# A change to a kernel

A Trainium2 kernel in raw Bass. Each change is traced through the code before it is run; then its result is given, and at the end why.

## The inputs

The reference program's inputs, by name, type and shape:

~~~text
x: float32 [16, 64, 128]
ctx_1024: float32 [16, 64, 128]
mask_BxS2_ik0: int32 [16, 64]
L0_xattn_w_q: float32 [128, 128]
L0_xattn_w_kv: float32 [128, 256]
L0_xattn_w_proj: float32 [128, 128]
L0_xattn_b_proj: float32 [128]
L0_xattn_g_x: float32 [128]
L0_xattn_b_x: float32 [128]
L0_xattn_g_kv: float32 [128]
L0_xattn_b_kv: float32 [128]
L0_ffn_Wq: float32 [16, 128, 64]
L0_ffn_Wk: float32 [16, 128, 64]
L0_ffn_Wv: float32 [16, 8, 128, 64]
L0_ffn_Wo: float32 [16, 8, 64, 128]
L0_ffn_Wsel_v: float32 [16, 8, 128]
L0_ffn_Wsel_o: float32 [16, 8, 128]
L0_ffn_ln1_g: float32 [128]
L0_ffn_ln1_b: float32 [128]
L0_ffn_ln2_g: float32 [128]
L0_ffn_ln2_b: float32 [128]
L0_ffn_W1: float32 [128, 512]
L0_ffn_b1: float32 [512]
L0_ffn_W2: float32 [512, 128]
L0_ffn_b2: float32 [128]
~~~

## The kernel

This version passes the check below. Parts that the changes do not touch are left out, as marked.

~~~python
from contextlib import ExitStack
import numpy as np
import concourse.bass as bass
from concourse import mybir
F32 = mybir.dt.float32
F32R = mybir.dt.float32r
BF16 = mybir.dt.bfloat16
I32 = mybir.dt.int32
ALU = mybir.AluOpType
ACT = mybir.ActivationFunctionType
AX_X = mybir.AxisListType.X
P = 128
BATCH, SEQ, DIM = 16, 64, 128
TILES = BATCH * SEQ // P
XH, XD = 16, 8
H, HD, E = 16, 64, 8
HP = H // 2
# ... lines 18 to 24 left out
SPLITS = 3
# ... lines 26 to 28 left out
C_ID, C_BLK, C_COS, C_SIN, C_RANK, C_END = 0, 128, 132, 164, 196, 204
C_COLS, C_ROWS = C_END, C_END + 16
C_ALL = C_ROWS + 3 * DIM
def constants():
    c = np.zeros((P, C_END), np.float32)
    c[:, C_ID:C_ID + P] = np.eye(P)
    own = np.arange(P)[:, None] // XD % 4 == np.arange(4)[None]
    c[:, C_BLK:C_BLK + 4] = own * np.float32(XD ** -0.5)
    inv = 10000.0 ** (-np.arange(HALF_ROT, dtype=np.float32) / HALF_ROT)
    angle = (np.arange(P) % SEQ).astype(np.float32)[:, None] * inv[None].astype(np.float32)
# ... lines 39 to 42 left out
    row = np.arange(P)
    sel = np.zeros((P, 2, E, P), np.float32)
    for pair in range(2):
        for e in range(E):
            for half in range(2):
                rows = (row // 32 == 2 * pair + half) & (row % 32 < 8 * SPLITS) & (row % 8 == e)
                sel[rows, pair, e, half * HD:(half + 1) * HD] = 1
# ... lines 50 to 59 left out
    def __init__(self, sem, per, first=0):
        self.sem, self.per, self.first = sem, per, first
    def at(self, i, k=None):
        return i * self.per + (self.per if k is None else k) + self.first
class QuarterCount:
    def __init__(self, shared, last, per):
        self.shared, self.last, self.per = shared, last, per
    def of(self, n):
        return self.last if n == QUARTERS - 1 else self.shared
    def at(self, n, k=None):
        before = 0 if n == QUARTERS - 1 else n * self.per
        return self.of(n), before + (self.per if k is None else k)
class Room:
    def __init__(self, hat, nT, kT, v, qd, p, mx, att, rc, o, oT, X, X0, X1):
        self.hat, self.nT, self.kT, self.v, self.qd, self.p, self.mx = hat, nT, kT, v, qd, p, mx
        self.att, self.rc, self.o, self.oT, self.X, self.X0, self.X1 = att, rc, o, oT, X, X0, X1
def layout(inputs, const):
# ... lines 77 to 83 left out
    cols[:, 8:12] = ff["b1"].reshape(4, P).T
    rows = [np.broadcast_to(a["L0_" + n], (P, DIM)) for n in ("xattn_b_proj", "ffn_ln2_g", "ffn_ln2_b")]
    out = {
# ... lines 87 to 89 left out
        "Wv": ff["Wv"].transpose(2, 0, 1, 3).reshape(P, H, E * HD),
        "Wo": ff["Wo"].reshape(HP, 2, E, HD, DIM).transpose(1, 3, 0, 2, 4).reshape(P, H, E * HD),
        "Wsel": np.concatenate([ff[n].reshape(H * E, DIM).T for n in ("Wsel_v", "Wsel_o")], 1),
        "W1": ff["W1"], "W2": ff["W2"].reshape(4, P, DIM).transpose(1, 0, 2),
        "params": np.concatenate([const, cols] + rows, 1),
    }
    return {n: np.ascontiguousarray(t) for n, t in out.items()}
def build(nc, x, ctx_in, mask, w_x, Wq, Wk, Wv, Wo, Wsel, W1, W2, const_params, const_sel, const_fill, const_idb,
          out):
    st = ExitStack()
    with st:
        def sb(name, shape, dt=F32):
            return st.enter_context(nc.sbuf_tensor(name, shape, dt))
        def sem(name, per=1, first=0):
            return Count(st.enter_context(nc.semaphore(name)), per, first)
        def quarter_sem(name, per=1):
            shared, last = (st.enter_context(nc.semaphore(name + end)) for end in ("", "_last"))
            return QuarterCount(shared, last, per)
        params = sb("params", [P, C_ALL])
        cst = params[:, 0:C_END]
        ident = cst[:, C_ID:C_ID + P]
# ... lines 111 to 118 left out
        Wq_sb = sb("Wq_sb", [P, H, HD])
        Wk_sb = sb("Wk_sb", [P, H, HD])
# ... lines 121 to 125 left out
        rows = params[:, C_ROWS:C_ROWS + 3 * DIM].rearrange("p (a d) -> p a d", a=3)
# ... lines 127 to 134 left out
        oT_all = sb("oT_all", [P, HP, TILES * P])
# ... lines 136 to 145 left out
        x_v = sb("x_v", [P, XH, XD + 1])
        x_qd = sb("x_qd", [P, 2, 2, 2, SEQ])
        x_p = sb("x_p", [P, XH, SEQ])
        x_mx = sb("x_mx", [P, XH])
        x_att = sb("x_att", [P, XH, SEQ])
        late_w = sb("late_w", [P, 16, P])
        x_rc = sb("x_rc", [P, XH])
        x_o = sb("x_o", [P, XH, XD])
        x_oT = sb("x_oT", [P, P])
        f_bn = sb("f_bn", [P, 6])
        f_mv = sb("f_mv", [P, 2])
        f_ve = sb("f_ve", [P, 3])
        x2_s = sb("x2_s", [P, DIM])
        gate_next = sb("gate_next", [P, 2, H, E])
        srcT = sb("srcT", [P, 2, P])
        srcT_hi = sb("srcT_hi", [P, 2, P], F32R)
        srcT_lo = sb("srcT_lo", [P, 2, P], F32R)
        sg = sb("sg", [P, 2 * H, E])
        lg_e = sb("lg_e", [P, 2 * H, E])
        top = sb("top", [P, 2, 2 * H])
        eq = sb("eq", [P, 2 * H, E])
        oh1 = sb("oh1", [P, 2 * H, E])
        oh2 = sb("oh2", [P, 2 * H, E])
        l2 = lg_e
        kk = sb("kk", [P, 2 * H])
        gate = sb("gate", [P, 2, 2, H, E])
        go3 = sb("go3", [P, QUADS, 4, 4, E], BF16)
        go_n = sb("go_n", [P, H, E])
# ... lines 174 to 180 stand in the diff
        tail_mv = sb("tail_mv", [P, 2, QUARTERS, QT, 2])
        tail_ve = sb("tail_ve", [P, 2, QUARTERS, 2, QT])
        with ExitStack() as phase_1:
            def sb_1(name, shape, dt=F32):
                return phase_1.enter_context(nc.sbuf_tensor(name, shape, dt))
            wv_hi = sb_1("wv_hi", [P, H, E * HD], F32R)
            wv_lo = sb_1("wv_lo", [P, H, E * HD], F32R)
            qk = sb_1("qk", [P, 2 * H, HD])
            kT = sb_1("kT", [P, HP, P])
            p_f = sb_1("p_f", [P, H, SEQ])
        with ExitStack() as arrival:
            big_w = arrival.enter_context(nc.sbuf_tensor("big_w", [P, H, E * HD], F32))
        wo_lo = sb("wo_lo", [P, H, E * HD], F32R)
        wo_hi = sb("wo_hi", [P, H, E * HD], F32R)
        g_hi = sb("g_hi", [P, 4, HTOK], F32R)
# ... lines 196 to 202 stand in the diff
        W1_sb = late_w[:, 8:12, :].rearrange("p h s -> p (h s)")
        W2_sb = late_w[:, 12:16, :]
        ps = st.enter_context(nc.psum_tensor("ps", [P, 8, 512], F32))
        Y = [ps[:, 0, :], ps[:, 1, :]]
        A = ps[:, 2:4, :].rearrange("p a b -> p (a b)")
        T = ps[:, 4:6, :].rearrange("p a b -> p (a b)")
        X = ps[:, 6:8, :].rearrange("p a b -> p (a b)")
        X0, X1 = ps[:, 6, :], ps[:, 7, :]
        room = Room(hat=x_hat, nT=x_nT, kT=x_kT, v=x_v, qd=x_qd, p=x_p, mx=x_mx, att=x_att, rc=x_rc,
                    o=x_o, oT=x_oT, X=X, X0=X0, X1=X1)
        spare = qk[:].rearrange("p h n -> p (h n)")
        beside_room = Room(
            hat=spare[:, 0:2 * P].rearrange("p (a d) -> p a d", a=2),
# ... lines 216 to 222 stand in the diff
        go_quads = go_n[:].rearrange("p (q h) e -> p q h e", q=QUADS)
        def go_part(k):
# ... lines 225 to 233 stand in the diff
            return beside_room if isinstance(j, int) and j == 1 else room
        loads = {n: sem("ld_" + n) for n in
                 ["sel", "x", "ctx", "mask", "vec", "xw", "qk", "wsel", "ff", "idb"]}
        ld_wv = [sem(f"ld_wv{k}") for k in range(H // 2)]
        ld_wo = [sem(f"ld_wo{k}") for k in range(HP)]
        wv_rounded, wv_split, wv_split_dve = sem("wv_rounded"), sem("wv_split"), sem("wv_split_dve")
        set_dve, set_pool = sem("set_dve"), sem("set_pool")
        HEAD_TILES = 2
        xs_bn, xs_mv, xs_r, xs_hat = sem("xs_bn"), sem("xs_mv"), sem("xs_r", 9), sem("xs_hat", 2)
        xs_tp, xs_n, xs_proj = sem("xs_tp"), sem("xs_n", 2), sem("xs_proj")
        xs_qk, xs_sa, xs_s = sem("xs_qk", 3), sem("xs_sa"), sem("xs_s")
        xs_mx, xs_e, xs_pt = sem("xs_mx"), sem("xs_e"), sem("xs_pt")
        xs_att, xs_pv, xs_rc, xs_o = sem("xs_att"), sem("xs_pv"), sem("xs_rc"), sem("xs_o")
        xs_ot, xs_otc, xs_pj, xs_x2 = sem("xs_ot"), sem("xs_otc"), sem("xs_pj"), sem("xs_x2")
        xs_b, xs_keep = sem("xs_b"), sem("xs_keep")
        fs_bn, fs_mv, fs_r, fs_src = sem("fs_bn"), sem("fs_mv"), sem("fs_r", 4), sem("fs_src")
        g_tp, g_srcT, g_g, g_lg, g_top = sem("g_tp"), sem("g_srcT"), sem("g_g"), sem("g_lg"), sem("g_top", 11)
        g_one, g_sig, g_gate = sem("g_one"), sem("g_sig"), sem("g_gate", 2)
        f_srcT, f_gate, f_q, f_k, f_qkev = sem("f_srcT"), sem("f_gate"), sem("f_q"), sem("f_k"), sem("f_qkev", 2)
        f_low = sem("f_low")
        f_go, f_gt, f_got, f_rot = sem("f_go", 5), sem("f_gt"), sem("f_got"), sem("f_rot", 4)
# ... lines 255 to 262 stand in the diff
        ORDER = (0, 3, 4, 1, 5, 6, 2, 7)
        PER_PAIR = E - DIRECT
        SPLIT_STEPS = HP * PER_PAIR
        LATE = 2
        VEC_LOADS, FF_LOADS = 2, 2
        p_res, p_bc, p_gm, p_main = sem("p_res"), sem("p_bc", STEPS), sem("p_gm", STEPS), sem("p_main", STEPS)
        wo_rounded, wo_split, p_hi = sem("wo_rounded"), sem("wo_split"), sem("p_hi", SPLIT_STEPS)
        p_lo, p_low = sem("p_lo", SPLIT_STEPS), sem("p_low", SPLIT_STEPS)
        WO_PIECES = H // 2
        TAIL_SHIFT = 31
        AHEAD = 4
        def early_tails(s, at, tail):
            for n in range(2):
                if s - TAIL_SHIFT * n in at:
                    tail(n, at.index(s - TAIL_SHIFT * n))
        def late_tails(steps, tail):
            for k in range(steps):
                tail(QUARTERS - 2, k)
                tail(QUARTERS - 1, k)
        def direct(s):
            return ORDER[s % E] < DIRECT
        def splits(s):
            return sum(not direct(t) for t in range(s + 1))
        t_acc, t_rt, t_bn, t_mv = [quarter_sem(*a) for a in (("t_acc",), ("t_rt",), ("t_bn", QT), ("t_mv", QT))]
        t_r, t_z, t_zt, t_y1 = [quarter_sem(*a) for a in (("t_r", 2), ("t_z", QT), ("t_zt",), ("t_y1",))]
        t_h, t_relu, t_o = [quarter_sem(*a) for a in (("t_h", 4), ("t_relu", 4), ("t_o",))]
        t_z2, t_z2t, u_bn = [quarter_sem(*a) for a in (("t_z2",), ("t_z2t",), ("u_bn", QT))]
# ... lines 290 to 292 left out
        def first(i):
            return isinstance(i, int) and i == 0
# ... lines 295 to 300 left out
        acc = [ps[:, 0, :], ps[:, 5, :]]
        BC = [ps[:, 1, :], ps[:, 6, :], ps[:, 7, :]]
        def tail_banks(n):
            a, h0, h1 = (1, 6, 7) if n == QUARTERS - 1 else (4, 2, 3)
            return ps[:, a, 0:QTOK], [ps[:, h0, 0:QTOK], ps[:, h1, 0:QTOK]]
        def columns(n):
            return slice(n % 2 * QTOK, (n % 2 + 1) * QTOK)
        att_flat, qT_flat = att[:, :, :].rearrange("p h s -> p (h s)"), q_T[:].rearrange("p k s -> p (k s)")
# ... lines 309 to 311 left out
        z_t = x_p[:, 0:8, :].rearrange("p h s -> p (h s)")
        z2_t = x_qd[:].rearrange("p b a h s -> p (b a h s)").rearrange("p (t d) -> p t d", t=HT)
        @block.sync
        def _(sp):
# ... lines 316 to 332 left out
            for k in range(HP):
                sp.wait_ge(f_y.sem, f_y.at(TILES - 1, 2 * k + 2))
                sp.dma_start(big_w[:, 2 * k:2 * k + 2, :], Wo[:, 2 * k:2 * k + 2, :]).then_inc(ld_wo[k].sem, 16)
            for n in range(QUARTERS):
                sp.wait_ge(*u_out.at(n))
                tiles = slice(n * QT, (n + 1) * QT)
# ... lines 339 to 342 left out
        def _(pe):
            def x_transpose(j):
                r = at_room(j)
                pe.wait_ge(xs_hat.sem, xs_hat.at(j))
                pe.transpose(r.X0[:, 0:P], r.hat[:, 0, :], ident)
                pe.transpose(r.X0[:, P:2 * P], r.hat[:, 1, :], ident).then_inc(xs_tp.sem, 1)
# ... lines 349 to 355 left out
            def x_scores(j, half):
# ... lines 357 to 361 left out
                def eight_heads(g0, g1):
                    for k in range(4):
                        pair, b = k // 2, k % 2
                        for g in (g0, g1):
                            at = SEQ * (2 * (2 * g + pair) + b)
                            mm = pe.matmul(r.X[:, at:at + SEQ],
                                           r.qd[32 * g:32 * g + 32, b, pair].rearrange("p h s -> p (h s)"),
                                           r.kT[32 * g:32 * g + 32, SEQ * b:SEQ * b + SEQ], start=False,
                                           stop=(g % 2 == 1 and k == 3), skip_group_check=True)
                    return mm
                if half == 0:
# ... lines 373 to 381 left out
            def x_ptrans(j):
                r = at_room(j)
                pe.wait_ge(xs_e.sem, xs_e.at(j))
                for k in range(8):
                    mm = pe.transpose(r.X[:, P * k:P * k + P], r.p[:, 2 * k:2 * k + 2, :].rearrange(
                        "p h s -> p (h s)"), ident)
                mm.then_inc(xs_pt.sem, 1)
            def x_values(j, half):
                r = at_room(j)
                if half == 0:
                    pe.wait_ge(xs_att.sem, xs_att.at(j))
                for k in range(XH // 2 * half, XH // 2 * (half + 1)):
                    for b in range(2):
                        h = (k + XH // 2 * b) % XH
                        rows = slice(SEQ * b, SEQ * b + SEQ)
                        mm = pe.matmul(x_o_bank(r, h)[rows, (XD + 1) * (h % 8):(XD + 1) * (h % 8 + 1)],
                                       r.att[rows, h, :], r.v[rows, h, :], start=True, stop=True)
                if half == 1:
                    mm.then_inc(xs_pv.sem, 1)
            def x_otrans(j):
                r = at_room(j)
                pe.wait_ge(xs_o.sem, xs_o.at(j))
                pe.transpose(r.X1[:, 0:P], r.o[:, :, :].rearrange("p h d -> p (h d)"), ident).then_inc(xs_ot.sem, 1)
# ... lines 405 to 408 left out
            def g_transpose(g):
                pe.wait_ge(fs_src.sem, fs_src.at(g))
                pe.transpose(X1[:, 3 * P:4 * P], src_all[:, g, :], ident).then_inc(g_tp.sem, 1)
# ... lines 412 to 414 left out
            def f_project(i, half):
                w, dst, done = ((Wq_sb, T, f_q), (Wk_sb, A, f_k))[half]
                pe.wait_ge(g_srcT.sem, g_srcT.at(i))
                if i > 0 and half == 0:
                    pe.wait_ge(f_att.sem, f_att.at(i, 0))
                if i > 0 and half == 1:
                    pe.wait_ge(f_e.sem, f_e.at(i, 0))
                for c in range(2):
                    mm = pe.matmul(dst[:, 512 * c:512 * c + 512], srcT[:, i % 2],
                                   w[:, 8 * c:8 * c + 8, :].rearrange("p h s -> p (h s)"), start=True, stop=True)
                mm.then_inc(done.sem, 1)
            def f_value(i, h):
                if h < 2 and not first(i):
                    pe.wait_ge(f_vg.sem, f_vg.at(i, h - 1))
                if h >= 2:
                    pe.wait_ge(f_vg.sem, f_vg.at(i, h - 1))
                if h == 0:
                    pe.wait_ge(f_low.sem, f_low.at(i))
                    if first(i):
                        pe.wait_ge(xs_x2.sem, xs_x2.at(1))
                        pe.wait_ge(wv_split.sem, 3)
                        pe.wait_ge(wv_split_dve.sem, 5)
                hi, lo = srcT_hi[:, i % 2], srcT_lo[:, i % 2]
                pe.matmul(Y[h % 2], hi, wv_hi[:, h, :], start=True, stop=False)
                pe.matmul(Y[h % 2], hi, wv_lo[:, h, :], start=False, stop=False)
                pe.matmul(Y[h % 2], lo, wv_hi[:, h, :], start=False, stop=True).then_inc(f_y.sem, 1)
            def f_turn(i, half, dst, done):
                added = (f_raq, f_rak)[half]
                pe.wait_ge(added.sem, added.at(i))
                for k in range(8):
                    mm = pe.transpose(dst[:, P * k:P * k + P],
                                      qk[:, H * half + 2 * k:H * half + 2 * k + 2, :].rearrange(
                                          "p h s -> p (h s)"), ident)
# ... lines 448 to 454 stand in the diff
                if not first(i):
                    pe.wait_ge(f_otev.sem, f_otev.at(i, 0))
                f_turn(i, 1, T, f_kt)
            def f_scores(i, half):
                if half == 0:
                    pe.wait_ge(f_qb.sem, f_qb.at(i))
                    pe.wait_ge(f_kb.sem, f_kb.at(i))
                for n in range(HP * half, HP * (half + 1)):
                    for a in range(2):
                        k, b = (n + HP * a) % H // 2, n % 2
                        rows, at = slice(HD * a, HD * a + HD), SEQ * (2 * k + b)
                        mm = pe.matmul(A[rows, at:at + SEQ], q_T[rows, k, SEQ * b:SEQ * b + SEQ],
                                       kT[rows, k, SEQ * b:SEQ * b + SEQ], start=True, stop=True)
                if half == 1:
                    mm.then_inc(f_s.sem, 1)
            def f_ptrans(i):
                pe.wait_ge(f_e.sem, f_e.at(i))
                if i > 0:
                    pe.wait_ge(f_got.sem, f_got.at(i - 1))
                for k in range(8):
                    mm = pe.transpose(T[:, P * k:P * k + P], p_f[:, 2 * k:2 * k + 2, :].rearrange(
                        "p h s -> p (h s)"), ident)
                mm.then_inc(f_pt.sem, 1)
            def d_gtrans(i):
                pe.wait_ge(f_go.sem, f_go.at(i))
# ... lines 480 to 486 stand in the diff
                mm.then_inc(f_gt.sem, 1)
            def d_values(i, half):
                if half == 0:
                    pe.wait_ge(f_att.sem, f_att.at(i))
# ... lines 491 to 511 stand in the diff
                if i > 0:
                    f_project(i, 0)
                    f_project(i, 1)
                if x is not None:
                    x_transpose(x)
                f_value(i, 2)
                f_value(i, 3)
                if x is not None:
                    x_project(x)
                if g is not None:
                    g_transpose(g)
# ... lines 523 to 528 stand in the diff
                f_value(i, 5)
                if x is not None:
# ... lines 531 to 538 stand in the diff
                f_value(i, 8)
                f_value(i, 9)
                f_scores(i, 0)
                f_scores(i, 1)
                f_value(i, 10)
                f_value(i, 11)
                if d is not None:
                    d_gtrans(d)
                if x is not None:
                    x_ptrans(x)
                f_value(i, 12)
                f_value(i, 13)
                if x is not None:
                    x_values(x, 0)
                    x_values(x, 1)
                f_value(i, 14)
                if x is not None:
                    x_otrans(x)
                f_value(i, 15)
                f_ptrans(i)
                if x is not None:
                    x_out(x)
            pe.wait_ge(loads["vec"].sem, 16 * VEC_LOADS)
            pe.wait_ge(loads["xw"].sem, 16)
            x_transpose(0)
            x_transpose(1)
            x_project(0)
            x_project(1)
# ... lines 567 to 616 left out
            def experts(hf, beside):
                pe.wait_ge(p_res.sem, p_res.at(hf))
                for t in range(HT):
                    pe.matmul(acc[hf][:, P * t:P * t + P], z2_t[:, t, :], ident, start=(t == 0), stop=False,
# ... lines 621 to 634 left out
            def turn_back(src, ready, n, done):
                pe.wait_ge(*ready.at(n))
                for t in range(QT):
                    mm = pe.transpose(tail_banks(n)[0][:, P * t:P * t + P], src[:, P * t:P * t + P], ident)
                mm.then_inc(done.of(n), 1)
# ... lines 640 to 645 left out
            def tail_last(n):
                turn_back(z2T[:, columns(n)], t_z2, n, t_z2t)
            def tail_hidden(n, k):
                if k == 0:
                    pe.wait_ge(*t_y1.at(n))
                if k >= 2:
                    pe.wait_ge(*t_relu.at(n, k - 1))
                pe.matmul(tail_banks(n)[1][k % 2], W1_sb[:, P * k:P * k + P], y1T[:, columns(n)], start=True,
                          stop=True).then_inc(t_h.of(n), 1)
            def tail_second(n, k):
                pe.wait_ge(*t_relu.at(n, k + 1))
                mm = pe.matmul(tail_banks(n)[0], W2_sb[:, k, :], hT[k][:, columns(n)], start=(k == 0), stop=(k == 3))
                if k == 3:
                    mm.then_inc(t_o.of(n), 1)
            def tail(n, k):
                if k == 0:
                    tail_rows(n)
                elif k == 1:
                    tail_columns(n)
                elif k < 6:
                    tail_hidden(n, k - 2)
                elif k < 10:
                    tail_second(n, k - 6)
                else:
                    tail_last(n)
            def first_half(s):
                if s == 0:
# ... lines 673 to 680 stand in the diff
            pe.wait_ge(f_got.sem, f_got.at(last - 1))
            pe.wait_ge(loads["sel"].sem, 16)
            experts(0, first_half)
            pe.wait_ge(loads["ff"].sem, 16 * FF_LOADS)
            pe.wait_ge(f_otev.sem, f_otev.at(last))
            pe.wait_ge(f_got.sem, f_got.at(last))
            experts(1, lambda s: early_tails(s, (1, 7, 14, 15, 16, 17, 18, 19, 20, 21, 24), tail))
            late_tails(11, tail)
        @block.scalar
        def _(act):
            def x_norm(j):
                r = at_room(j)
                act.wait_ge(xs_tp.sem, xs_tp.at(j))
                act.activation(r.nT[:, 0, :], r.X0[:, 0:P], ACT.Identity, bias=COL["b_x"],
                               scale=COL["g_x"]).then_inc(xs_n.sem, 1)
                act.activation(r.nT[:, 1, :], r.X0[:, P:2 * P], ACT.Identity, bias=COL["b_kv"],
                               scale=COL["g_kv"]).then_inc(xs_n.sem, 1)
            def x_exp(j):
                r = at_room(j)
                act.wait_ge(xs_mx.sem, xs_mx.at(j))
                for h in range(XH):
                    e = act.activation(r.p[:, h, :], r.X[:, SEQ * h:SEQ * h + SEQ], ACT.Exp, bias=r.mx[:, h:h + 1])
                e.then_inc(xs_e.sem, 1)
            def x_keep(j):
                act.wait_ge(xs_x2.sem, xs_x2.at(j))
                act.activation(x2_all[:, j, :], x2_s[:], ACT.Copy).then_inc(xs_keep.sem, 1)
            def x_center(j):
# ... lines 708 to 711 left out
                for k, t in ((0, x_all), (1, c_all)):
                    act.activation(r.hat[:, k, :], t[:, j, :], ACT.Identity, bias=x_nb[:, k, j:j + 1],
                                   scale=x_r[:, k, j:j + 1]).then_inc(xs_hat.sem, 1)
            def x_src(j):
                act.wait_ge(fs_r.sem, fs_r.at(j))
                act.activation(src_all[:, j, :], x2_s[:], ACT.Identity, bias=f_ve[:, 2:3],
                               scale=f_ve[:, 1:2]).then_inc(fs_src.sem, 1)
            def x_att_copy(j):
                r = at_room(j)
                act.wait_ge(xs_pt.sem, xs_pt.at(j))
                act.activation(r.att[:].rearrange("p h s -> p (h s)"), r.X, ACT.Copy).then_inc(xs_att.sem, 1)
            def x_ot_copy(j):
                r = at_room(j)
                act.wait_ge(xs_ot.sem, xs_ot.at(j))
                act.activation(r.oT[:], r.X1[:, 0:P], ACT.Copy).then_inc(xs_otc.sem, 1)
            def g_src(g):
# ... lines 728 to 730 left out
                act.activation(srcT[:, g % 2], X1[:, 3 * P:4 * P], ACT.Copy).then_inc(g_srcT.sem, 1)
            def g_src_hi(g):
                act.wait_ge(g_srcT.sem, g_srcT.at(g))
                act.activation(srcT_hi[:, g % 2], srcT[:, g % 2], ACT.Copy).then_inc(f_srcT.sem, 1)
            def g_logit(g):
                act.wait_ge(g_g.sem, g_g.at(g))
                act.activation(lg_e[:].rearrange("p h e -> p (h e)"), X1[:, P:3 * P], ACT.Exp,
                               scale=-1.0).then_inc(g_lg.sem, 1)
            def g_plus_one(g):
                act.wait_ge(g_lg.sem, g_lg.at(g))
                act.activation(lg_e[:], lg_e[:], ACT.Copy, bias=1.0).then_inc(g_one.sem, 1)
            def f_take_gates(i):
                act.wait_ge(g_gate.sem, g_gate.at(i))
                if not first(i):
                    act.wait_ge(f_vg.sem, f_vg.at(i, 0))
                if i >= 2:
                    act.wait_ge(f_go.sem, f_go.at(i - 2))
                act.activation(gate[:, i % 2], gate_next[:], ACT.Copy).then_inc(f_gate.sem, 1)
            def f_q_out(i):
                act.wait_ge(f_q.sem, f_q.at(i))
                act.activation(qk[:, 0:H, NROT:HD], proj(0)[:, :, NROT:HD], ACT.Copy).then_inc(f_qkev.sem, 1)
            def f_k_out(i):
                act.wait_ge(f_k.sem, f_k.at(i))
                act.activation(qk[:, H:2 * H, NROT:HD], proj(1)[:, :, NROT:HD], ACT.Copy).then_inc(f_qkev.sem, 1)
            def f_q_copy(i):
                act.wait_ge(f_qt.sem, f_qt.at(i))
                act.activation(q_T[:].rearrange("p k s -> p (k s)"), A, ACT.Copy,
                               scale=float(HD) ** -0.5).then_inc(f_qb.sem, 1)
            def f_k_copy(i):
                act.wait_ge(f_kt.sem, f_kt.at(i))
                act.activation(kT[:].rearrange("p k s -> p (k s)"), T, ACT.Copy).then_inc(f_kb.sem, 1)
# ... lines 762 to 778 stand in the diff
                    act.wait_ge(f_gt.sem, f_gt.at(i, 0))
                act.activation(go_part(0), go_quads, ACT.Copy).then_inc(f_go.sem, 1)
            def d_go_mid(i):
                act.wait_ge(f_go.sem, f_go.at(i, 3))
                act.activation(go_part(1), go_quads, ACT.Copy).then_inc(f_go.sem, 1)
            def d_gt_copy(i):
                act.wait_ge(f_gt.sem, f_gt.at(i))
# ... lines 786 to 792 stand in the diff
                act.wait_ge(ld_wo[k].sem, 16)
                act.activation(wo_part[0][:, k, DIRECT:E, :], wo_now[:, k, DIRECT:E, :], ACT.Copy).then_inc(
                    wo_rounded.sem, 1)
            def tile(i, d, g, x):
                if g is not None and i > 0:
                    x_keep(g)
                if i > 0:
                    f_q_out(i)
                    f_k_out(i)
                if x is not None:
                    x_norm(x)
                if x is not None and x + 1 < TILES:
                    x_center(x + 1)
                if i == TILES - 1:
                    round_wo(0)
                if g is not None and i > 0:
                    x_src(g)
                if g is not None:
                    g_src(g)
                    g_logit(g)
# ... lines 813 to 826 stand in the diff
                    x_exp(x)
                if d is not None:
                    d_gt_copy(d)
                if x is not None:
                    x_att_copy(x)
                f_exps(i)
                if x is not None:
                    x_ot_copy(x)
                f_att_copy(i)
                if g is not None:
                    f_take_gates(g)
            act.wait_ge(set_pool.sem, 1)
            act.activation(warm_up[:], powers[:, 0:1], ACT.Exp)
            act.wait_ge(loads["vec"].sem, 16 * VEC_LOADS)
            def round_wv(lo, hi):
                for k in range(lo, hi):
                    act.wait_ge(ld_wv[k].sem, 16)
                    act.activation(wv_hi[:, 2 * k:2 * k + 2, :], wv_raw[:, 2 * k:2 * k + 2, :],
                                   ACT.Copy).then_inc(wv_rounded.sem, 1)
            x_center(0)
            x_center(1)
            x_norm(0)
            x_norm(1)
            x_exp(0)
            x_att_copy(0)
            round_wv(0, 2)
            x_exp(1)
# ... lines 854 to 875 left out
            tile(TILES - 1, TILES - 2, None, None)
            round_wo(2)
            round_wo(3)
            def experts(hf, beside):
                for s in range(STEPS):
                    if not direct(s):
                        q = splits(s) - 1
                        act.wait_ge(p_gm.sem, p_gm.at(hf, s + 1))
                        if hf == 1 or q >= 4:
                            act.wait_ge(p_low.sem, p_low.at(hf, q - 3))
                        act.activation(g_hi[:, q % 4, :], g_ring[s % RING], ACT.Copy).then_inc(p_hi.sem, 1)
                    beside(s)
            def tail_take(n):
                act.wait_ge(p_low.sem, p_low.at(n // 2))
                act.activation(r1T[:, columns(n)], acc[n // 2][:, columns(n)], ACT.Copy).then_inc(t_acc.of(n), 1)
            def tail_gain(n):
                act.wait_ge(*t_zt.at(n))
                act.activation(y1T[:, columns(n)], tail_banks(n)[0], ACT.Identity, bias=COL["ln1_b"],
                               scale=COL["ln1_g"]).then_inc(t_y1.of(n), 1)
            def tail_relu(n, k):
                act.wait_ge(*t_h.at(n, k + 1))
                act.activation(hT[k][:, columns(n)], tail_banks(n)[1][k % 2], ACT.Relu,
                               bias=b1_sb[:, k:k + 1]).then_inc(t_relu.of(n), 1)
            def tail(n, k):
                if k == 0:
                    tail_gain(n)
                else:
# ... lines 903 to 915 stand in the diff
                    round_wo(4 + (8, 16, 21, 28).index(s))
            experts(0, first_half)
            act.wait_ge(loads["ff"].sem, 16 * FF_LOADS)
            tail_take(0)
            tail_take(1)
            experts(1, lambda s: early_tails(s, (13, 16, 17, 18, 19), tail))
            tail_take(2)
            tail_take(3)
            late_tails(5, tail)
        @block.vector
        def _(dve):
            def x_stats(lo, hi):
                for j in range(lo, hi):
                    dve.bn_stats(x_bn[:, 0, j, :], x_all[:, j, :]).then_inc(xs_bn.sem, 1)
                    dve.bn_stats(x_bn[:, 1, j, :], c_all[:, j, :]).then_inc(xs_bn.sem, 1)
                dve.wait_ge(xs_bn.sem, 2 * hi)
                for j in range(lo, hi):
                    for k in range(2):
                        dve.bn_aggr(x_mv[:, k, j, :], x_bn[:, k, j, :]).then_inc(xs_mv.sem, 1)
            def x_bias(j):
                if not first(j):
                    dve.wait_ge(fs_src.sem, fs_src.at(j, 0))
                    dve.wait_ge(xs_keep.sem, xs_keep.at(j, 0))
                dve.tensor_tensor(x2_s[:], x_all[:, j, :], rows[:, 0, :], ALU.add).then_inc(xs_b.sem, 1)
            def x_blocks(j):
                r = at_room(j)
                dve.wait_ge(xs_proj.sem, xs_proj.at(j))
                q = r.X0[:, 2 * P:3 * P].rearrange("p (b o s) -> p b o s", b=2, o=1)
                dve.tensor_tensor(r.qd[:].rearrange("p b a h s -> p b (a h) s"), q.broadcast_to([P, 2, 4, SEQ]),
                                  head_block.rearrange("p (o h q) -> p o h q", o=1, q=1).broadcast_to([P, 2, 4, SEQ]),
                                  ALU.mult).then_inc(xs_qk.sem, 1)
                dve.tensor_tensor(r.kT[:], r.X0[:, 3 * P:4 * P], keep_k[:, j, :], ALU.mult).then_inc(xs_qk.sem, 1)
                dve.tensor_scalar(r.v[:, :, 0:XD], r.X0[:, 0:P].rearrange("p (h d) -> p h d", d=XD), 1.0, None,
                                  ALU.mult).then_inc(xs_qk.sem, 1)
            def x_soft(j):
# ... lines 951 to 953 left out
                dve.tensor_reduce(r.mx[:], s, AX_X, ALU.max, negate=True).then_inc(xs_mx.sem, 1)
            def x_divide(j):
                r = at_room(j)
                dve.wait_ge(xs_pv.sem, xs_pv.at(j))
                o = r.X.rearrange("p (a n) -> p a n", a=2)[:, :, 0:8 * (XD + 1)].rearrange("p a (h d) -> p a h d", h=8)
                rc = r.rc[:].rearrange("p (a h) -> p a h", a=2)
                dve.reciprocal(rc, o[:, :, :, XD]).then_inc(xs_rc.sem, 1)
                dve.wait_ge(xs_rc.sem, xs_rc.at(j))
                dve.tensor_tensor(r.o[:].rearrange("p (a h) d -> p a h d", a=2), o[:, :, :, 0:XD],
                                  rc.unsqueeze(3).broadcast_to([P, 2, 8, XD]), ALU.mult).then_inc(xs_o.sem, 1)
# ... lines 964 to 978 left out
            def g_top2(g, start, end):
                rank = rank_t.unsqueeze(1).broadcast_to([P, 2 * H, E])
                def at(step):
                    turn = start <= step < end
                    if turn and step >= 3:
                        dve.wait_ge(g_top.sem, g_top.at(g, step - 2))
                    return turn
                if at(1):
                    dve.wait_ge(g_one.sem, g_one.at(g))
                    dve.reciprocal(sg[:], lg_e[:]).then_inc(g_sig.sem, 1)
# ... lines 989 to 1003 left out
                                                 op1=ALU.add).then_inc(g_top.sem, 1)
                    if k == 0 and at(8):
                        dve.tensor_reduce(top[:, 1, :], l2[:], AX_X, ALU.max).then_inc(g_top.sem, 1)
            def f_rope(i, half):
                a = slice(H * half, H * half + H)
                part = proj(half)[:, :, 0:NROT]
                dve.wait_ge(f_qkev.sem, f_qkev.at(i, half + 1))
                dve.tensor_tensor(rot_s[:, a, :], part, sin_t.unsqueeze(1).broadcast_to([P, H, NROT]),
                                  ALU.mult).then_inc(f_rot.sem, 1)
                dve.tensor_tensor((part, rot_ck)[half], part, cos_t.unsqueeze(1).broadcast_to([P, H, NROT]),
                                  ALU.mult).then_inc(f_rot.sem, 1)
            def f_rot_q(i):
                h, part = HALF_ROT, proj(0)[:, :, 0:NROT]
                dve.wait_ge(f_rot.sem, f_rot.at(i, 2))
                dve.tensor_tensor(qk[:, 0:H, 0:h], part[:, :, 0:h], rot_s[:, 0:H, h:2 * h], ALU.add).then_inc(f_raq.sem, 1)
                dve.tensor_tensor(qk[:, 0:H, h:2 * h], part[:, :, h:2 * h], rot_s[:, 0:H, 0:h],
                                  ALU.add).then_inc(f_raq.sem, 1)
            def f_gate_value(i, h):
                if h == 0:
                    dve.wait_ge(f_gate.sem, f_gate.at(i))
                dve.wait_ge(f_y.sem, f_y.at(i, h + 1))
                if h % 2 == 0 and (h >= 4 or not first(i)):
                    dve.wait_ge(f_es.sem, f_es.at(i, 3 * (h // 2 - 1)))
                dve.tensor_tensor(gy[:, h % 4], Y[h % 2].rearrange("p (e n) -> p e n", e=E),
                                  gate[:, i % 2, 0, h, :].unsqueeze(2).broadcast_to([P, E, HD]),
                                  ALU.mult).then_inc(f_vg.sem, 1)
            def f_soft(i):
                dve.wait_ge(f_s.sem, f_s.at(i))
# ... lines 1032 to 1042 stand in the diff
            def d_go_rest(i):
                dve.wait_ge(f_go.sem, f_go.at(i, 2))
                dve.tensor_tensor(go_quads, go_quads, go_part(0), ALU.subtract).then_inc(f_go.sem, 1)
            def d_go_low(i):
                dve.wait_ge(f_go.sem, f_go.at(i, 4))
                dve.tensor_tensor(go_part(2), go_quads, go_part(1), ALU.subtract).then_inc(f_go.sem, 1)
            def tile(i, d, g, x):
                if g is not None and i > 0:
                    x_end(g)
                f_gate_value(i, 0)
                f_gate_value(i, 1)
                f_rope(i, 0)
                f_rot_q(i)
                f_rope(i, 1)
                f_gate_value(i, 2)
                if g is not None:
                    g_top2(g, 0, 1)
                f_gate_value(i, 3)
                if x is not None:
                    x_blocks(x)
                if d is not None:
                    d_divide(d)
                f_gate_value(i, 4)
                f_gate_value(i, 5)
                if d is not None:
                    d_go_rest(d)
                if g is not None:
# ... lines 1070 to 1167 left out
            def tail_gain(n):
                dve.wait_ge(*u_mv.at(n))
                for t in range(QT):
                    dve.scalar_tensor_tensor(out=z_t[:, columns(n)][:, P * t:P * t + P],
                                             in0=tail_banks(n)[0][:, P * t:P * t + P],
                                             scalar=tail_mv[:, 1, n, t, 0:1], in1=rows[:, 1, :], op0=ALU.subtract,
# ... lines 1174 to 1181 left out
            def tail_bias():
                dve.wait_ge(loads["ff"].sem, 16 * FF_LOADS)
                dve.tensor_tensor(x2_all[:], x2_all[:], rows[:, 2, :].unsqueeze(1).broadcast_to([P, TILES, DIM]),
# ... lines 1185 to 1233 left out
        def _(pool):
            def x_rstd(n, lo, hi):
                t = slice(lo, hi)
# ... lines 1237 to 1269 left out
            def f_rot_k(i):
                h, a = HALF_ROT, slice(H, 2 * H)
                pool.wait_ge(f_rot.sem, f_rot.at(i))
# ... lines 1273 to 1275 left out
            def f_expert_sum(i, pair):
# ... lines 1277 to 1282 left out
                if pair == 0 and not first(i):
                    pool.wait_ge(f_pv.sem, f_pv.at(i, 0))
                pool.tensor_tensor(v[:, 2 * pair:2 * pair + 2, 0:HD], g[:, :, 0, :], g[:, :, 1, :],
# ... lines 1286 to 1352 left out
def kernel(**inputs):
# ... lines 1354 to 1366 left out
    args.append(nc.dram_tensor("out_0", (BATCH, SEQ, DIM), F32, kind="ExternalOutput").ap())
# ... lines 1368 to 1370 left out
~~~

## The check

Each version is built for the chip and then run in the instruction-level simulator with its race detector on. The run must end, and the outputs must be finite and agree with the reference within bounds. A version can fail by a data race, a semaphore race, a deadlock, NaN or inf, wrong values, a read of memory that it has not written, or a refusal by the build. The simulator fills memory that was never written with NaN and refuses most reads of bytes that still belong to an earlier tile.

## Change 1, to the kernel above

~~~diff
--- before.py
+++ after.py
@@ -174,7 +174,8 @@
         q_T = sb("q_T", [P, HP, P])
         f_mx = sb("f_mx", [P, H])
         att = sb("att", [P, H, SEQ])
-        v = sb("v", [P, H, HD + 1])
+        v = sb("v", [P, H, HD])
+        f_sum = sb("f_sum", [P, H])
         gy = sb("gy", [P, 4, E, HD])
         f_rc = sb("f_rc", [P, H])
         tail_bn = sb("tail_bn", [P, 2, QUARTERS, QT, 6])
@@ -196,7 +197,6 @@
         g_lo = sb("g_lo", [P, 4, HTOK], F32R)
         rot_s = kT[:].rearrange("p k t -> p (k t)").rearrange("p (h n) -> p h n", n=NROT)
         rot_ck = p_f[:, 0:8, :].rearrange("p h s -> p (h s)").rearrange("p (h n) -> p h n", n=NROT)
-        o_sb = x_p
         gy_flat = gy[:].rearrange("p k e n -> p (k e n)")
         mask_k = gy_flat[:, 0:TILES * P].bitcast(I32).rearrange("p (t s) -> p t s", t=TILES)
         sel = late_w[:, 0:8, :].rearrange("p h s -> p (h s)").bitcast(BF16).rearrange("p (a m) -> p a m", m=P)
@@ -216,7 +216,7 @@
             nT=spare[:, 2 * P:4 * P].rearrange("p (a d) -> p a d", a=2),
             kT=spare[:, 4 * P:5 * P], oT=kT[:, 0, :], o=kT[:, 1, :].rearrange("p (h d) -> p h d", d=XD),
             qd=spare[:, 8 * P:12 * P].rearrange("p (b a h s) -> p b a h s", b=2, a=2, h=2),
-            v=v[:, :, HD - XD:HD + 1], p=p_f, mx=f_mx, att=att, rc=f_rc,
+            v=v[:, :, HD - XD - 1:HD], p=p_f, mx=f_mx, att=att, rc=f_rc,
             X=ps[:, 0:2, :].rearrange("p a b -> p (a b)"), X0=ps[:, 0, :], X1=ps[:, 1, :])
         def x_o_bank(r, h):
             return (r.X0, r.X1)[h // 8]
@@ -225,9 +225,8 @@
             return go3[:, :, :, k, :]
         def proj(half):
             return (T, A)[half].rearrange("p (h n) -> p h n", h=H)
-        def o_banks():
-            return (ps[:, 2:4, 0:7 * (HD + 1)].rearrange("p a (h d) -> p a h d", h=7),
-                    ps[:, 4, 0:2 * (HD + 1)].rearrange("p (h d) -> p h d", h=2))
+        def sum_bank(a):
+            return ps[:, 2 + a, 0:HP]
         def gt_bank(i):
             return ps[:, 2 if i == TILES - 1 else 4, 0:2 * P].bitcast(BF16)
         def at_room(j):
@@ -255,8 +254,8 @@
         f_raq, f_rak = sem("f_raq", 2), sem("f_rak", 2)
         f_qt, f_kt, f_qb, f_kb = sem("f_qt"), sem("f_kt"), sem("f_qb"), sem("f_kb")
         f_s, f_m, f_e = sem("f_s"), sem("f_m"), sem("f_e")
-        f_pt, f_att, f_pv, f_rcs = sem("f_pt"), sem("f_att"), sem("f_pv"), sem("f_rcs", 2)
-        f_on, f_ot, f_otev = sem("f_on", 2), sem("f_ot"), sem("f_otev")
+        f_pt, f_att, f_pv, f_rcs = sem("f_pt"), sem("f_att"), sem("f_pv"), sem("f_rcs")
+        f_sm, f_otev, f_pvh = sem("f_sm"), sem("f_otev"), sem("f_pvh", 2)
         f_y, f_vg, f_es = sem("f_y", H), sem("f_vg", H), sem("f_es", 3 * H // 2)
         STEPS = HP * E
         DIRECT = 3
@@ -448,7 +447,6 @@
                 mm.then_inc(done.sem, 1)
             def f_qtrans(i):
                 if not first(i):
-                    pe.wait_ge(f_on.sem, f_on.at(i, 0))
                     pe.wait_ge(f_rcs.sem, f_rcs.at(i, 0))
                 f_turn(i, 0, A, f_qt)
             def f_ktrans(i):
@@ -480,7 +478,7 @@
                 if i < TILES - 1:
                     pe.wait_ge(f_kb.sem, f_kb.at(i + 1))
                 if i == TILES - 1:
-                    pe.wait_ge(f_on.sem, f_on.at(i))
+                    pe.wait_ge(f_rcs.sem, f_rcs.at(i))
                 for q in range(QUADS):
                     mm = pe.transpose(gt_bank(i)[:, P * q:P * q + P], go3[:, q].rearrange("p h s e -> p (h s e)"),
                                       identb[:])
@@ -491,21 +489,29 @@
                     pe.wait_ge(f_es.sem, f_es.at(i))
                     if not (isinstance(i, int) and i == TILES - 1):
                         pe.wait_ge(f_raq.sem, f_raq.at(i + 1))
-                        pe.wait_ge(f_rot.sem, f_rot.at(i + 1))
-                for n in range(H // 2 * half, H // 2 * (half + 1)):
-                    for b in range(2):
-                        h, rows = (n + H // 2 * b) % H, slice(SEQ * b, SEQ * b + SEQ)
-                        mm = pe.matmul(ps[rows, 2 + h // 7, (HD + 1) * (h % 7):(HD + 1) * (h % 7 + 1)],
-                                       att[rows, h, :], v[rows, h, :], start=True, stop=True)
+                for bank in range(2):
+                    if half == 1:
+                        pe.wait_ge(f_pvh.sem, f_pvh.at(i, bank + 1))
+                    for k in range(4 * bank, 4 * bank + 4):
+                        for b in range(2):
+                            a, rows = (b + half) % 2, slice(SEQ * b, SEQ * b + SEQ)
+                            mm = pe.matmul(T[HD * a:HD * a + HD, P * k + SEQ * b:P * k + SEQ * b + SEQ],
+                                           v[rows, 2 * k + a, :], att[rows, 2 * k + a, :], start=True, stop=True)
+                    if half == 0:
+                        mm.then_inc(f_pvh.sem, 1)
                 if half == 1:
                     mm.then_inc(f_pv.sem, 1)
-            def d_otrans(i):
-                pe.wait_ge(f_on.sem, f_on.at(i))
-                pe.wait_ge(f_rcs.sem, f_rcs.at(i))
-                for k in range(HP):
-                    mm = pe.transpose(T[:, P * k:P * k + P],
-                                      o_sb[:, 2 * k:2 * k + 2, :].rearrange("p h s -> p (h s)"), ident)
-                mm.then_inc(f_ot.sem, 1)
+            def d_sums(i):
+                pe.wait_ge(f_e.sem, f_e.at(i))
+                if not (isinstance(i, int) and i == TILES - 1):
+                    pe.wait_ge(f_rot.sem, f_rot.at(i + 1))
+                by_batch = f_sum[:, :].rearrange("p (k b) -> p b k", b=2)
+                for a in range(2):
+                    own = slice(HD * a, HD * a + HD)
+                    for b in range(2):
+                        mm = pe.matmul(sum_bank(a)[SEQ * b:SEQ * b + SEQ, :], ident[own, own], by_batch[own, b, :],
+                                       start=True, stop=True)
+                mm.then_inc(f_sm.sem, 1)
             def tile(i, d, g, x):
                 f_value(i, 0)
                 f_value(i, 1)
@@ -523,6 +529,7 @@
                 if d is not None:
                     d_values(d, 0)
                     d_values(d, 1)
+                    d_sums(d)
                 if g is not None:
                     g_logits(g)
                 f_value(i, 4)
@@ -531,8 +538,6 @@
                     x_scores(x, 0)
                     x_scores(x, 1)
                 f_qtrans(i)
-                if d is not None:
-                    d_otrans(d)
                 f_value(i, 6)
                 f_value(i, 7)
                 f_ktrans(i)
@@ -673,8 +678,7 @@
                     d_values(last, 0)
                 if s == 1:
                     d_values(last, 1)
-                if s == 7:
-                    d_otrans(last)
+                    d_sums(last)
                 if s == 12:
                     d_gtrans(last)
             last = TILES - 1
@@ -762,17 +766,12 @@
             def f_exps(i):
                 act.wait_ge(f_m.sem, f_m.at(i))
                 for h in range(H):
-                    e = act.activation(p_f[:, h, :], A[:, SEQ * h:SEQ * h + SEQ], ACT.Exp, bias=f_mx[:, h:h + 1], accum_out=f_rc[:, h:h + 1])
+                    e = act.activation(p_f[:, h, :], A[:, SEQ * h:SEQ * h + SEQ], ACT.Exp, bias=f_mx[:, h:h + 1],
+                                       accum_out=f_sum[:, h:h + 1])
                 e.then_inc(f_e.sem, 1)
             def f_att_copy(i):
                 act.wait_ge(f_pt.sem, f_pt.at(i))
                 act.activation(att[:].rearrange("p h s -> p (h s)"), T, ACT.Copy).then_inc(f_att.sem, 1)
-            def d_o_out(i):
-                act.wait_ge(f_rcs.sem, f_rcs.at(i))
-                wide_o, last_o = o_banks()
-                act.activation(o_sb[:, 0:14, :].rearrange("p (a h) d -> p a h d", a=2), wide_o[:, :, :, 0:HD],
-                               ACT.Copy).then_inc(f_on.sem, 1)
-                act.activation(o_sb[:, 14:16, :], last_o[:, :, 0:HD], ACT.Copy).then_inc(f_on.sem, 1)
             def d_go_hi(i):
                 act.wait_ge(f_go.sem, f_go.at(i, 1))
                 if i > 0:
@@ -786,7 +785,7 @@
                 act.activation(goT_all[:, :, P * i:P * i + P], gt_bank(i).rearrange("p (q t) -> p q t", q=QUADS),
                                ACT.Copy).then_inc(f_got.sem, 1)
             def d_ot_copy(i):
-                act.wait_ge(f_ot.sem, f_ot.at(i))
+                act.wait_ge(f_pv.sem, f_pv.at(i))
                 act.activation(oT_all[:, :, bass.ds(i * P, P)], T.rearrange("p (h t) -> p h t", h=HP),
                                ACT.Copy).then_inc(f_otev.sem, 1)
             def round_wo(k):
@@ -813,14 +812,12 @@
                     g_plus_one(g)
                 if d is not None:
                     d_go_hi(d)
-                    d_o_out(d)
+                    d_ot_copy(d)
                     d_go_mid(d)
                 if g is not None:
                     g_src_hi(g)
                 if i == TILES - 1:
                     round_wo(1)
-                if d is not None:
-                    d_ot_copy(d)
                 f_q_copy(i)
                 f_k_copy(i)
                 if x is not None:
@@ -903,13 +900,11 @@
                     tail_relu(n, k - 1)
             def first_half(s):
                 if s == 2:
-                    d_o_out(TILES - 1)
+                    d_ot_copy(TILES - 1)
                 if s == 5:
                     d_go_hi(TILES - 1)
                 if s == 8:
                     d_go_mid(TILES - 1)
-                if s == 11:
-                    d_ot_copy(TILES - 1)
                 if s == 15:
                     d_gt_copy(TILES - 1)
                 if s in (8, 16, 21, 28):
@@ -1032,11 +1027,8 @@
                 s = A.rearrange("p (h s) -> p h s", h=H)
                 dve.tensor_reduce(f_mx[:], s, AX_X, ALU.max, negate=True).then_inc(f_m.sem, 1)
             def d_divide(i):
-                dve.wait_ge(f_pv.sem, f_pv.at(i))
-                wide_o, last_o = o_banks()
-                dve.reciprocal(f_rc[:, 0:14].rearrange("p (a h) -> p a h", a=2),
-                               wide_o[:, :, :, HD]).then_inc(f_rcs.sem, 1)
-                dve.reciprocal(f_rc[:, 14:16], last_o[:, :, HD]).then_inc(f_rcs.sem, 1)
+                dve.wait_ge(f_sm.sem, f_sm.at(i))
+                dve.reciprocal(f_rc[:].rearrange("p (k a) -> p a k", a=2), ps[:, 2:4, 0:HP]).then_inc(f_rcs.sem, 1)
                 dve.wait_ge(f_rcs.sem, f_rcs.at(i))
                 dve.tensor_tensor(go_n[:], gate[:, i % 2, 1], f_rc[:].unsqueeze(2).broadcast_to([P, H, E]),
                                   ALU.mult).then_inc(f_go.sem, 1)
~~~

### Trace

1. The hunks, in order.
- `v` loses its 65th column; `f_sum [P, H]` is new.
- The alias `o_sb = x_p` goes.
- `beside_room.v` becomes columns 55:64 of `v`.
- `o_banks` goes; `sum_bank(a)` is bank 2+a, columns 0:8.
- Semaphores: `f_rcs` has per 1; `f_on` and `f_ot` go; `f_sm` (1) and `f_pvh` (2) come.
- `f_qtrans` loses the `f_on` wait; `d_gtrans(last)` waits `f_rcs`.
- `d_values` writes the transposed product into T (banks 4 and 5); `d_otrans` goes; `d_sums` writes banks 2 and 3. The call sites change in `tile` and `first_half`.
- ACT: `accum_out=f_sum`; `d_o_out` goes; `d_ot_copy` waits `f_pv` and moves earlier.
- DVE: `d_divide` waits `f_sm` and takes one reciprocal.

2. Layout of the product. `f_scores` writes A at partition (a, query), column block 2k+b. `f_ptrans` turns block pair k, so `att` is [(b, key), 2k+a, query]. New matmul: stationary `v[rows, 2k+a, :]`, moving `att[rows, 2k+a, :]`, output T[64a.., 128k+64b..]. The result is T[(a, d), k, (b, query)]. The old transposes of `o_sb` pairs gave the same arrangement, so `oT_all` has the same meaning. k=0, b=1, half 0: a=1, head 1, partitions 64:128, columns 64:128. k=3, b=0, half 1: a=1, head 7, partitions 64:128, columns 384:448. k=7, b=1, half 1: a=0, head 14, partitions 0:64, columns 960:1024. Each (k, a, b) is written exactly once over the two halves.

3. Layout of the sums. `f_exps` puts the sum for block 2k+b at partition (a, query) of `f_sum`. `by_batch[own, b, :]` is [64, 8] with step 2; the stationary `ident[own, own]` is a 64x64 identity on the same partitions. Output `sum_bank(a)[(b, query), k]` is the sum for head 2k+a. The reciprocal writes `f_rc` viewed as `p a k` from `ps[:, 2:4, 0:HP]`, both [128, 2, 8], so head 2k+a lands in column 2k+a, which the gate multiply expects. No mask stands between exp and transpose in the f path, so the row sum equals the old ones-column product. The layout is correct.

4. Do two row tiles of PE collide in a PSUM bank? The Trainium skill's PSUM page gives the measured collision for different row tiles into one bank and quadrant, while an AWS guide quoted there is stricter and names the bank. Half 0 uses row 0 to partitions 0:64 and row 64 to 64:128, so quadrants stay apart in bank 4. Half 1 crosses them: row 64 now writes partitions 0:64. `f_pvh.at(i, 1)` = 2i+1 follows the last bank-4 matmul of half 0, and `at(i, 2)` = 2i+2 follows bank 5; matmuls complete in program order by that skill's TensorE page. For i=0 these are 1 and 2, for i=7 they are 15 and 16. Could adjacent matmuls to one bank in different quadrants be refused? In the passing `x_values`, k=7, b=1 (head 15, X1, partitions 64:128) is followed directly by k=8, b=0 (head 8, X1, partitions 0:64), with no wait. `f_scores` does the same at n=7, a=1 and n=8, a=0 in bank 3. That pattern is thus accepted at least at a boundary; the new loop makes it dense. `d_sums` has row tile 0 in bank 2 and row tile 64 in bank 3. This place keeps some residual risk.

5. Is T free at `d_values(d)` in tile i=d+1? T held `proj(0)`. Its readers are `f_q_out`, the rope and `f_rot_q`. `f_raq.at(i)` counts both additions of `f_rot_q`, which follow `f_rot.at(i, 2)` and `f_qkev`. `f_att.at(d)` covers the older copy. For d=7 no projection follows, and `f_att` suffices. `acc[1]` is bank 5, but `experts(1)` starts behind `f_otev.at(last)`.

6. Is A free at `d_sums`? It waits `f_rot.at(d+1)` = 4(d+2), all four rope operations; `f_qkev` before the last two covers `f_k_out`. For the last tile, `f_e.at(7)` covers the exp reads. Afterwards `f_qtrans(i)` waits `f_rcs.at(i, 0)` = i, the reciprocal of tile i-1. `d_gtrans(last)` overwrites bank 2 after `f_rcs.at(7)` = 8. Both overwrites stand behind the reader.

7. T afterwards: `d_ot_copy(d)` waits `f_pv.at(d)`, raised by the last half-1 matmul. `f_ktrans` waits `f_otev.at(i, 0)` = i. ACT reads banks 4 and 5 while DVE reads 2 and 3, so these do not share a bank. `d_gtrans` in bank 4 waits `f_kb.at(i+1)`, which follows `f_ktrans`.

8. `f_sum` is rewritten by `f_exps(i)` after `f_m`, `f_s` and `f_scores(i)`, and PE reached those through `f_rcs` of tile i-1, hence after `f_sm`. `f_e` rides on the sixteenth activation on an in-order engine. The ACT page states that the accumulator output sums along the free dimension. The writer precedes the reader and the next write follows it.

9. Deadlock. In tile i PE needs `f_es(d)`, `f_raq(i)` and `f_rot(i)`, all raised on DVE before `f_gate_value(i, 2)` or by the pool. DVE then waits `f_sm` in `d_divide`; PE raises it before `f_value(i, 4)`. ACT `d_go_hi` waits `f_go.at(d, 1)`, from that same `d_divide`; `d_ot_copy` follows. In `experts(0)`, PE raises `f_pv` and `f_sm` at s=1, ACT copies at s=2, and PE needs the copy only before `experts(1)`. No cycle shows.

10. The ones column. `beside_room.v[:, :, 8]` is now column 63. `x_blocks` writes columns 55:63. The line that sets the ones is left out; the diff leaves it unchanged, so it fits if it goes by the room's view or fills all of `v`. Could the expert sum destroy column 63 while room 1 needs it? `f_value(0, 0)` waits `xs_x2.at(1)`, after `x_values(1)`, and the sum follows f_value. That overwrite is ordered.

11. Removed alias and space. Without `o_sb`, `x_p` has fewer users; `x_exp` follows the previous `x_ptrans` through PE order. `v` shrinks by 64 bytes per partition and `f_sum` adds 64. Semaphores stay at the same number. Operands are fp32, and the output start partitions and the operand starts are 0 or 64, in legal row and column tiles.

12. Weighing. No certain fault appears. The riskiest new access is half 1 of `d_values`, where the other row tile writes the same bank and quadrant; `pe.wait_ge(f_pvh.sem, f_pvh.at(i, bank + 1))` closes it. The leftover doubts are a bank-wide check on row tiles and the unseen ones memset. The forecast is a pass.

Verdict before the run: it passes the check (chance of passing: 80 in 100).

### Result

The version passed the check. It also gave the right result on a Trainium2 chip.

## Why change 1 passed

A near version failed with a data race:

~~~text
PsumBankConflict: PSUM bank conflict (core 0): PE WRITE(ps) and the earlier PE WRITE(ps) both use PSUM bank 5, partitions 0-31, and nothing orders them: the earlier instruction is PE instruction #343 and engine PE is only synchronized with PE instructions through #319. PSUM collision: two Tensor Engine matmuls from different row tiles (stationary operands at SBUF partitions 64 and 0, tiling mode 64x64) write the same PSUM bank quadrant (partitions 0-63 and 0-63) without ordering. The PE array runs different row tiles of one tiling mode concurrently; on trn2 this is NRT error 1004 (PSUM_COLLISION) at 4 or more fp32 columns per matmul and silently wrong sums at 1-2 columns.
[cut]
~~~

From that version to this one:

~~~diff
--- before.py
+++ after.py
@@ -256,5 +256,5 @@
         f_s, f_m, f_e = sem("f_s"), sem("f_m"), sem("f_e")
         f_pt, f_att, f_pv, f_rcs = sem("f_pt"), sem("f_att"), sem("f_pv"), sem("f_rcs")
-        f_sm, f_otev = sem("f_sm"), sem("f_otev")
+        f_sm, f_otev, f_pvh = sem("f_sm"), sem("f_otev"), sem("f_pvh", 2)
         f_y, f_vg, f_es = sem("f_y", H), sem("f_vg", H), sem("f_es", 3 * H // 2)
         STEPS = HP * E
@@ -490,10 +490,14 @@
                     if not (isinstance(i, int) and i == TILES - 1):
                         pe.wait_ge(f_raq.sem, f_raq.at(i + 1))
-                for n in range(H // 2 * half, H // 2 * (half + 1)):
-                    for b in range(2):
-                        h, rows = (n + H // 2 * b) % H, slice(SEQ * b, SEQ * b + SEQ)
-                        to = slice(HD * (h % 2), HD * (h % 2) + HD)
-                        mm = pe.matmul(T[to, P * (h // 2) + SEQ * b:P * (h // 2) + SEQ * b + SEQ],
-                                       v[rows, h, :], att[rows, h, :], start=True, stop=True)
+                for bank in range(2):
+                    if half == 1:
+                        pe.wait_ge(f_pvh.sem, f_pvh.at(i, bank + 1))
+                    for k in range(4 * bank, 4 * bank + 4):
+                        for b in range(2):
+                            a, rows = (b + half) % 2, slice(SEQ * b, SEQ * b + SEQ)
+                            mm = pe.matmul(T[HD * a:HD * a + HD, P * k + SEQ * b:P * k + SEQ * b + SEQ],
+                                           v[rows, 2 * k + a, :], att[rows, 2 * k + a, :], start=True, stop=True)
+                    if half == 0:
+                        mm.then_inc(f_pvh.sem, 1)
                 if half == 1:
                     mm.then_inc(f_pv.sem, 1)
~~~

The change holds. The most fragile place is `d_values`. Each head's product has its contraction rows in row tile 0 or 64, and its output goes to partitions 0:64 or 64:128 of bank 4 or 5.

In half 0, `a = (b + half) % 2` sends row tile 0 to partitions 0:64 and row tile 64 to 64:128. Half 1 crosses them, so the other row tile writes the same bank and quadrants. `pe.wait_ge(f_pvh.sem, f_pvh.at(i, bank + 1))` holds each bank's second half behind `mm.then_inc(f_pvh.sem, 1)`, which rides on that bank's last half-0 matmul.

The near version had no such wait. With `h = (n + H // 2 * b) % H`, row tile 64 writes heads 8, 10, 12 and 14 to bank 5, partitions 0:64, at n = 0, 2, 4, 6. Row tile 0 then writes head 8 to the same place at n = 8. The message names bank 5, stationary partitions 64 and 0, and partitions 0-63 twice. The pair is likely head 14 at n = 6 against head 8 at n = 8.

The rule comes from the message and the Trainium skill's PSUM page: two matmuls of different row tiles of one tiling mode may not write one bank and quadrant unordered. Issue order on one engine does not satisfy it.

The trace in hindsight. The forecast was right. Step 4 decided it: it found the crossed row tiles in half 1 and closed them with the `f_pvh` waits, whose values 1 and 2 for i=0 and 15 and 16 for i=7 recount correctly. 

The simulator pass and the right chip result settle step 4's doubt about a bank-wide rule for this kernel: the dense half-0 pattern, two row tiles in one bank but different quadrants, was accepted and gave right values. The near version's message also names the bank quadrant.

Step 10 rested on the left-out line that sets the ones column, and on left-out code between `x_values(1)` and `xs_x2`. The pass shows nothing went wrong there. Step 9 relied in part on pool code that is left out.

To carry over. When a change lets matmuls from different stationary row tiles write one PSUM bank, list row tile, bank and output partitions for each matmul. Wherever two row tiles of one tiling mode meet in the same bank and quadrant, look for a semaphore wait or an explicit drain between them, even though both run on the Tensor Engine.
